# Two-layer graph network (normalised adjacency layer, then masked attention layer) as one hand-synchronised five-engine pipeline over eight batches

A Trainium2 kernel in raw Bass, reviewed for correctness before it was run.

## The reference

~~~python
import numpy as np
import jax
import jax.numpy as jnp
def _softmax(x, axis=-1):
    return jax.nn.softmax(x, axis=axis)
def _gelu(x):
    return jax.nn.gelu(x, approximate=True)
def _silu(x):
    return jax.nn.silu(x)
def _sigmoid(x):
    return jax.nn.sigmoid(x)
def _layernorm(x, axis=-1, eps=1e-05):
    m = jnp.mean(x, axis=axis, keepdims=True)
    v = jnp.var(x, axis=axis, keepdims=True)
    return (x - m) / jnp.sqrt(v + eps)
def _scatter_add(tgt, idx, src, axis=0):
    return tgt.at[idx].add(src)
def _segment_sum(src, seg, n):
    return jax.ops.segment_sum(src, seg, n)
kernel_name = 'mk_adj_preln_d2_adj_r2_0f9d6b'
def setup_inputs(seed: int=0):
    np.random.seed(seed)
    _w = jnp.asarray
    def _rec_inputs():
        import jax
        import jax.numpy as jnp
        _gk = jax.random.key(seed)
        x = -0.0003929 + 0.9999 * jax.random.normal(jax.random.fold_in(_gk, 1), (8, 1024, 256), jnp.float32)
        _w = (1.0 + jnp.arange(1024, dtype=jnp.float32)) ** (-0.5)
        _w = _w / _w.mean()
        _pij = jnp.clip(0.00195312 * _w[:, None] * _w[None, :], 0.0, 1.0)
        _a = jax.random.uniform(jax.random.fold_in(_gk, 2), (1024, 1024)) < _pij
        _a = jnp.logical_or(_a, jnp.swapaxes(_a, -1, -2))
        _a = jnp.logical_or(_a, jnp.eye(1024, dtype=bool))
        _af = _a.astype(jnp.float32)
        _af = _af * jax.random.uniform(jax.random.fold_in(_gk, 3), (1024, 1024), jnp.float32, 0.05, 1)
        adj = _af
        return (x, adj)
    x, adj = _rec_inputs()
    def _L0_gnn_setup():
        import jax, jax.numpy as jnp
        import numpy as np
        B, N, F_IN, F_OUT = (16, 1024, 256, 256)
        key = jax.random.key(seed)
        k1, k2, k3 = jax.random.split(key, 3)
        x = jax.random.normal(k1, (B, N, F_IN), dtype=jnp.float32)
        adj = jax.random.uniform(k2, (N, N), dtype=jnp.float32)
        bound = np.sqrt(6.0 / F_OUT)
        weight = jax.random.uniform(k3, (F_IN, F_OUT), dtype=jnp.float32, minval=-bound, maxval=bound)
        bias = jnp.zeros((F_OUT,), dtype=jnp.float32)
        return {'x': x, 'adj': adj, 'weight': weight, 'bias': bias}
    _L0_gnn_all = _L0_gnn_setup()
    _L0_gnn_in = {k: v for k, v in _L0_gnn_all.items() if k in ('weight', 'bias')}
    del _L0_gnn_all
    def _L1_gnn_setup():
        import jax, jax.numpy as jnp
        import numpy as np
        ALPHA = 0.2
        key = jax.random.key(seed)
        k0, k1, k2, k3 = jax.random.split(key, 4)
        B, N, C, F = (64, 512, 256, 256)
        x = jax.random.normal(k0, (B, N, C), dtype=jnp.float32)
        W = jax.random.normal(k1, (C, F), dtype=jnp.float32) * (1.414 / np.sqrt(C + F))
        a = jax.random.normal(k2, (2 * F, 1), dtype=jnp.float32) * (1.414 / np.sqrt(2 * F + 1))
        beta = jnp.ones((1,), dtype=jnp.float32)
        mask = (jax.random.uniform(k3, (N, N)) < 0.3).astype(jnp.float32)
        return {'x': x, 'W': W, 'a': a, 'beta': beta, 'mask': mask}
    _L1_gnn_all = _L1_gnn_setup()
    _L1_gnn_in = {k: v for k, v in _L1_gnn_all.items() if k in ('W', 'a', 'beta')}
    del _L1_gnn_all
    return {'x': x, 'adj': adj, 'L0_gnn_weight': _L0_gnn_in['weight'], 'L0_gnn_bias': _L0_gnn_in['bias'], 'L1_gnn_W': _L1_gnn_in['W'], 'L1_gnn_a': _L1_gnn_in['a'], 'L1_gnn_beta': _L1_gnn_in['beta']}
def reference(x, adj, L0_gnn_weight, L0_gnn_bias, L1_gnn_W, L1_gnn_a, L1_gnn_beta):
    import jax
    import jax.numpy as jnp
    def _L0_gnn_ref(x, adj, weight, bias):
        import jax, jax.numpy as jnp
        import numpy as np
        B, N, F_IN, F_OUT = (16, 1024, 256, 256)
        deg = adj.sum(axis=1)
        deg_inv_sqrt = jnp.where(deg > 0, jax.lax.rsqrt(deg), 0.0)
        norm_adj = adj * deg_inv_sqrt[:, None] * deg_inv_sqrt[None, :]
        support = jnp.einsum('bni,io->bno', x, weight)
        output = jnp.einsum('nm,bmo->bno', norm_adj, support)
        return output + bias
    def _L1_gnn_ref(x, W, a, beta, mask):
        import jax, jax.numpy as jnp
        import numpy as np
        ALPHA = 0.2
        F_ = W.shape[1]
        h = jnp.einsum('bnc,cf->bnf', x, W)
        a1, a2 = (a[:F_, 0], a[F_:, 0])
        s1 = jnp.einsum('bnf,f->bn', h, a1)
        s2 = jnp.einsum('bnf,f->bn', h, a2)
        e = jax.nn.leaky_relu(s1[:, :, None] + s2[:, None, :], negative_slope=ALPHA)
        e = e * mask[None, :, :]
        att = jax.nn.softmax(e, axis=2)
        h_prime = jnp.einsum('bij,bjf->bif', att, h)
        return jax.nn.elu(h_prime + beta * h)
    h = jnp.maximum(_layernorm(x, axis=-1), 0.0)
    x = x + _L0_gnn_ref(h, adj, L0_gnn_weight, L0_gnn_bias)
    h = jnp.maximum(_layernorm(x, axis=-1), 0.0)
    x = x + _L1_gnn_ref(h, L1_gnn_W, L1_gnn_a, L1_gnn_beta, adj)
    return x
_drawn_inputs = setup_inputs
def setup_inputs(seed=0):
    import zlib
    import numpy as np
    out = dict(_drawn_inputs(seed))
    spreads = {'L0_gnn_bias': (0.0, 0.1)}
    factors = {'L1_gnn_a': 8.0}
    for name, (base, spread) in spreads.items():
        noise = np.random.default_rng([zlib.crc32(name.encode()), seed]).standard_normal(out[name].shape)
        drawn = base * np.exp(spread * noise) if base else spread * noise
        out[name] = jnp.asarray(drawn.astype(out[name].dtype))
    for name, factor in factors.items():
        out[name] = (out[name] * factor).astype(out[name].dtype)
    return out
~~~

## The kernel

A first version; none has passed the check yet.

The kernel keeps the adjacency resident in SBUF, in fp32 rows and as a scaled, transposed fp16 high/low pair. It streams eight batches through both layers. Each trip of `run` finishes batch b-1, does attention for batch b, and does layer 0 plus the second norm for batch b+1.

Large products use three fp16 matmuls on high/low halves to stay near fp32 accuracy. Leaky ReLU is folded into `relu(4z)+z`, `beta*h` into the diagonal of the unnormalised attention, and row sums into the scale of the final ELU. All ordering uses counting semaphores, and the middle six trips run as a register loop of two trips per pass.

~~~python
from contextlib import ExitStack
import concourse.bass as bass
from concourse import mybir
ALU = mybir.AluOpType
ACT = mybir.ActivationFunctionType
AX = mybir.AxisListType
F32 = mybir.dt.float32
F16 = mybir.dt.float16
P = 128
B, N, C = 8, 1024, 256
NT = N // P
CT = C // P
HALF = 512
NK = N // HALF
TK = HALF // P
GROUPS = NK * CT
EPS = 1e-5
SLOPE = 0.2
ADJ_SCALE = 8.0
W_SCALE = 16.0
LOWEST = -3.0e38
RING = 4
ELU_RING = 2
ADJ_CUTS = 4
CUT = N // ADJ_CUTS
PAIRS = 3
def two_layers(nc, x, adj, w0, bias, w1, a, beta, out):
    with ExitStack() as ctx:
        def sb(name, shape, dt):
            return ctx.enter_context(nc.sbuf_tensor(name, shape, dt))
        def sem(name):
            return ctx.enter_context(nc.semaphore(name))
        adj_rows = sb("adj_rows", [P, NT, N], F32)
        adjT_hi = sb("adjT_hi", [P, NT, N], F16)
        adjT_lo = sb("adjT_lo", [P, NT, N], F16)
        xin = sb("xin", [P, 2, NT, C], F32)
        xmid = sb("xmid", [P, 2, NT, C], F32)
        h_f32 = sb("h_f32", [P, NT, C], F32)
        h1_hi = sb("h1_hi", [P, NT, C], F16)
        h1_lo = sb("h1_lo", [P, NT, C], F16)
        h2_hi = sb("h2_hi", [P, 2, NT, C], F16)
        h2_lo = sb("h2_lo", [P, 2, NT, C], F16)
        u_hi = sb("u_hi", [P, CT, HALF], F16)
        u_lo = sb("u_lo", [P, CT, HALF], F16)
        v_hi = sb("v_hi", [P, CT, HALF], F16)
        v_lo = sb("v_lo", [P, CT, HALF], F16)
        pT_hi = sb("pT_hi", [P, NK, NT, HALF], F16)
        pT_lo = sb("pT_lo", [P, NK, NT, HALF], F16)
        score = sb("score", [P, RING, N], F32)
        s2_rows = sb("s2_rows", [P, N], F32)
        elu_neg = sb("elu_neg", [P, ELU_RING, C], F32)
        elu_pos = sb("elu_pos", [P, ELU_RING, C], F32)
        ident = sb("ident", [P, P], F32)
        ones = sb("ones", [P, P], F32)
        bias_rows = sb("bias_rows", [P, C], F32)
        w0_hi = sb("w0_hi", [P, CT, C], F16)
        w0_lo = sb("w0_lo", [P, CT, C], F16)
        w1_hi = sb("w1_hi", [P, CT, C], F16)
        w1_lo = sb("w1_lo", [P, CT, C], F16)
        wa_rows = sb("wa_rows", [P, 2, C], F32)
        beta_col = sb("beta_col", [P, 1], F32)
        a_cols = sb("a_cols", [P, 2 * CT], F32)
        neg_half = sb("neg_half", [P, NT], F32)
        deg = sb("deg", [P, NT], F32)
        deg_pos = sb("deg_pos", [P, NT], F32)
        dinv = sb("dinv", [P, NT], F32)
        dinv_out = sb("dinv_out", [P, NT], F32)
        st1 = sb("st1", [P, NT, 6], F32)
        mv1 = sb("mv1", [P, NT, 2], F32)
        ve1 = sb("ve1", [P, NT], F32)
        rs1 = sb("rs1", [P, NT], F32)
        sc1 = sb("sc1", [P, NT], F32)
        mr1 = sb("mr1", [P, NT], F32)
        sh1 = sb("sh1", [P, NT], F32)
        st2 = sb("st2", [P, NT, 6], F32)
        mv2 = sb("mv2", [P, NT, 2], F32)
        ve2 = sb("ve2", [P, NT], F32)
        sc2 = sb("sc2", [P, NT], F32)
        mr2 = sb("mr2", [P, NT], F32)
        sh2 = sb("sh2", [P, NT], F32)
        s1_col = sb("s1_col", [P, 2, NT], F32)
        s1_col4 = sb("s1_col4", [P, 2, NT], F32)
        s2_col = sb("s2_col", [P, NT], F32)
        dots_out = sb("dots_out", [P, C], F32)
        max5 = sb("max5", [P, NT], F32)
        neg_max = sb("neg_max", [P, NT], F32)
        row_sum = sb("row_sum", [P, 2, NT], F32)
        beta_sum = sb("beta_sum", [P, NT], F32)
        sum_scaled = sb("sum_scaled", [P, NT], F32)
        inv_sum = sb("inv_sum", [P, 2, NT], F32)
        w0_raw = score[:, 0, 0:CT * C].rearrange("p (k c) -> p k c", k=CT)
        w1_raw = score[:, 0, CT * C:2 * CT * C].rearrange("p (k c) -> p k c", k=CT)
        w1T = score[:, 1, 0:CT * C].rearrange("p (k c) -> p k c", k=CT)
        a_wide = score[:, 1, CT * C:CT * C + 4 * P].rearrange("p (k c) -> p k c", k=2 * CT)
        mix_ps = ctx.enter_context(nc.psum_tensor("mix_ps", [P, 2, HALF], F32))
        proj_ps = ctx.enter_context(nc.psum_tensor("proj_ps", [P, TK, C], F32))
        tr_ps = ctx.enter_context(nc.psum_tensor("tr_ps", [P, 2, N], F32))
        small_loaded = sem("small_loaded")
        adj_loaded = [sem(f"adj_loaded_{cut}") for cut in range(ADJ_CUTS)]
        x_loaded = [sem(f"x_loaded_{parity}") for parity in range(2)]
        out_stored = [[sem(f"out_stored_{parity}_{k}") for k in range(NK)] for parity in range(2)]
        consts = sem("consts")
        wide_made, wT_tr, wT_made, wa_done, wa_made = map(sem, ("wide_made", "wT_tr", "wT_made", "wa_done", "wa_made"))
        w_split, w_scaled, deg_made, dinv_made = map(sem, ("w_split", "w_scaled", "deg_made", "dinv_made"))
        adjT_tr, adjT_hi_made, adjT_lo_made = map(sem, ("adjT_tr", "adjT_hi_made", "adjT_lo_made"))
        bn1, stats1, norm1_step, norm1, h1_made, h1_hi_made, h1_split, biased = map(
            sem, ("bn1", "stats1", "norm1_step", "norm1", "h1_made", "h1_hi_made", "h1_split", "biased"))
        u_done, u_hi_made, u_split, p0_done, x1_made = map(sem, ("u_done", "u_hi_made", "u_split", "p0_done", "x1_made"))
        bn2, stats2, norm2_step, norm2, h2_made, h2_hi_made, h2_split = map(
            sem, ("bn2", "stats2", "norm2_step", "norm2", "h2_made", "h2_hi_made", "h2_split"))
        dots, dots4, s2_diag, s2_done, s2_made = map(sem, ("dots", "dots4", "s2_diag", "s2_done", "s2_made"))
        relu_made, leaky, masked, neg_max_made, exp_made, beta_made, p_made = map(
            sem, ("relu_made", "leaky", "masked", "neg_max_made", "exp_made", "beta_made", "p_made"))
        p_tr, pT_hi_made, pT_split = map(sem, ("p_tr", "pT_hi_made", "pT_split"))
        v_done, v_hi_made, v_split, p1_done = map(sem, ("v_done", "v_hi_made", "v_split", "p1_done"))
        scaled, inv_made = map(sem, ("scaled", "inv_made"))
        elu_exp, elu_relu, elu_low, elu_sum, out_made = map(sem, ("elu_exp", "elu_relu", "elu_low", "elu_sum", "out_made"))
        adj_cols = adj.rearrange("(t p) m -> p t m", p=P)
        x_rows = x.rearrange("b (t p) c -> b p t c", p=P)
        out_rows = out.rearrange("b (t p) c -> b p t c", p=P)
        def wait(eng, semaphore, value):
            if not isinstance(value, int) or value > 0:
                eng.wait_ge(semaphore, value)
        passed = sem("passed")
        def wait_first(eng, semaphore, value):
            if not isinstance(value, int):
                eng.wait_ge(semaphore, value)
                eng.sem_inc(passed, 1)
            elif value > 0:
                eng.wait_ge(semaphore, value)
        def bank_end(t):
            return t // 2 * 2 + 2
        def of(rows, batch):
            if isinstance(batch, int):
                return rows[batch]
            return rows[bass.ds(batch, 1)].rearrange("o p t c -> p (o t) c")
        def iterations(eng, run):
            run(-1, -1, 0)
            run(0, 0, 0)
            with eng.Fori(0, PAIRS) as q:
                run(q * 2 + 1, 1, q)
                run(q * 2 + 2, 2, q)
            run(B - 1, B - 1, 0)
            run(B, B, 0)
        def has_prev(s): return s >= 1
        def has_attn(s): return 0 <= s < B
        def has_next(s): return s < B - 1
        block = ctx.enter_context(nc.Block())
        @block.sync
        def _(sp):
            for cut in range(ADJ_CUTS):
                sp.dma_start(adj_rows[:, :, cut * CUT:(cut + 1) * CUT],
                             adj_cols[:, :, cut * CUT:(cut + 1) * CUT]).then_inc(adj_loaded[cut], 16)
            def load(b, s):
                wait(sp, x1_made, NT * (b - 1))
                sp.dma_start(xin[:, s % 2], of(x_rows, b)).then_inc(x_loaded[s % 2], 16)
            def store(b, s):
                for k in range(NK):
                    sp.wait_ge(out_made, ELU_RING + NT * b + TK * (k + 1))
                    sp.dma_start(of(out_rows, b)[:, k * TK:(k + 1) * TK],
                                 xmid[:, s % 2, k * TK:(k + 1) * TK]).then_inc(out_stored[s % 2][k], 16)
            load(0, 0)
            load(1, 1)
            load(2, 2)
            with sp.Fori(0, 2) as q:
                for c in range(2):
                    load(q * 2 + c + 3, c + 3)
                    store(q * 2 + c, c)
            load(7, 7)
            for b in range(4, B):
                store(b, b)
            for parity in range(2):
                for k in range(NK):
                    sp.wait_ge(out_stored[parity][k], 16 * (B // 2))
        @block.gpsimd
        def _(pool):
            pool.memset(elu_neg[:], 0.0).then_inc(out_made, ELU_RING)
            pool.memset(ident[:], 0.0).then_inc(consts, 1)
            pool.memset(ones[:], 1.0).then_inc(consts, 1)
            pool.memset(neg_half[:], -0.5).then_inc(consts, 1)
            pool.wait_ge(consts, 3)
            pool.affine_select(out=ident[:], in_=ident[:], compare_op=ALU.not_equal, fill=1.0, base=0,
                               pattern=[[-1, P]], channel_multiplier=1).then_inc(consts, 1)
            pool.wait_ge(deg_made, NT)
            pool.tensor_scalar(deg_pos[:], deg[:], 0.0, None, ALU.is_gt).then_inc(dinv_made, 1)
            pool.tensor_scalar(dinv_out[:], deg[:], 1.2e-38, None, ALU.max).then_inc(dinv_made, 1)
            pool.wait_ge(dinv_made, 2)
            pool.tensor_tensor(dinv[:], dinv_out[:], neg_half[:], ALU.pow).then_inc(dinv_made, 1)
            pool.wait_ge(dinv_made, 3)
            pool.tensor_tensor(dinv[:], dinv[:], deg_pos[:], ALU.mult).then_inc(dinv_made, 1)
            pool.wait_ge(dinv_made, 4)
            pool.tensor_scalar(dinv_out[:], dinv[:], 1.0 / (ADJ_SCALE * W_SCALE), None, ALU.mult).then_inc(dinv_made, 1)
            def norm_1(bb, k):
                t = slice(k * TK, (k + 1) * TK)
                n = 4 * (NK * bb + k)
                wait_first(pool, stats1, NT * bb + TK * (k + 1))
                pool.tensor_scalar(ve1[:, t], mv1[:, t, 1], EPS, None, ALU.add).then_inc(norm1_step, 1)
                pool.wait_ge(norm1_step, n + 1)
                pool.tensor_tensor(rs1[:, t], ve1[:, t], neg_half[:, t], ALU.pow).then_inc(norm1_step, 1)
                pool.wait_ge(norm1_step, n + 2)
                pool.tensor_tensor(sc1[:, t], rs1[:, t], dinv[:, t], ALU.mult).then_inc(norm1_step, 1)
                pool.wait_ge(norm1_step, n + 3)
                pool.tensor_tensor(mr1[:, t], mv1[:, t, 0], sc1[:, t], ALU.mult).then_inc(norm1_step, 1)
                wait_first(pool, norm1_step, n + 4)
                pool.tensor_scalar(sh1[:, t], mr1[:, t], -1.0, None, ALU.mult).then_inc(norm1, 1)
            def norm_2(bb, k):
                t = slice(k * TK, (k + 1) * TK)
                n = 3 * (NK * bb + k)
                wait_first(pool, stats2, NT * bb + TK * (k + 1))
                pool.tensor_scalar(ve2[:, t], mv2[:, t, 1], EPS, None, ALU.add).then_inc(norm2_step, 1)
                pool.wait_ge(norm2_step, n + 1)
                pool.tensor_tensor(sc2[:, t], ve2[:, t], neg_half[:, t], ALU.pow).then_inc(norm2_step, 1)
                pool.wait_ge(norm2_step, n + 2)
                pool.tensor_tensor(mr2[:, t], mv2[:, t, 0], sc2[:, t], ALU.mult).then_inc(norm2_step, 1)
                wait_first(pool, norm2_step, n + 3)
                pool.tensor_scalar(sh2[:, t], mr2[:, t], -1.0, None, ALU.mult).then_inc(norm2, 1)
            def split_1(bb, k):
                for t in range(k * TK, (k + 1) * TK):
                    if t == 0:
                        wait(pool, u_done, GROUPS * bb)
                    wait_first(pool, h1_made, NT * bb + t + 1)
                    pool.tensor_copy(h1_hi[:, t], h_f32[:, t]).then_inc(h1_hi_made, 1)
                    pool.wait_ge(h1_hi_made, NT * bb + t + 1)
                    pool.tensor_tensor(h1_lo[:, t], h_f32[:, t], h1_hi[:, t], ALU.subtract).then_inc(h1_split, 1)
            def split_2(bb, s, k):
                for t in range(k * TK, (k + 1) * TK):
                    if t == 0:
                        wait(pool, v_done, GROUPS * (bb - 1))
                    wait_first(pool, h2_made, NT * bb + t + 1)
                    pool.tensor_copy(h2_hi[:, s % 2, t], h_f32[:, t]).then_inc(h2_hi_made, 1)
                    pool.wait_ge(h2_hi_made, NT * bb + t + 1)
                    pool.tensor_tensor(h2_lo[:, s % 2, t], h_f32[:, t], h2_hi[:, s % 2, t], ALU.subtract).then_inc(h2_split, 1)
            def add_bias(bb, s):
                for t in range(NT):
                    pool.wait_ge(h1_made, NT * bb + t + 1)
                    pool.tensor_tensor(xin[:, s % 2, t], xin[:, s % 2, t], bias_rows[:], ALU.add).then_inc(biased, 1)
            def output(bb, s, k):
                for t in range(k * TK, (k + 1) * TK):
                    pool.wait_ge(elu_low, NT * bb + t + 1)
                    pool.tensor_tensor(xmid[:, s % 2, t], xmid[:, s % 2, t], elu_neg[:, t % ELU_RING], ALU.add).then_inc(elu_sum, 1)
                    pool.wait_ge(elu_sum, NT * bb + t + 1)
                    pool.tensor_tensor(xmid[:, s % 2, t], xmid[:, s % 2, t], elu_pos[:, t % ELU_RING], ALU.add).then_inc(out_made, 1)
            def run(b, s, q):
                if has_next(s):
                    norm_1(b + 1, 0)
                    norm_1(b + 1, 1)
                if has_prev(s):
                    output(b - 1, s - 1, 0)
                if has_next(s):
                    split_1(b + 1, 0)
                    split_1(b + 1, 1)
                    add_bias(b + 1, s + 1)
                if has_prev(s):
                    output(b - 1, s - 1, 1)
                if has_next(s):
                    norm_2(b + 1, 0)
                    split_2(b + 1, s + 1, 0)
                    norm_2(b + 1, 1)
                    split_2(b + 1, s + 1, 1)
            pool.wait_ge(dinv_made, 5)
            pool.wait_ge(small_loaded, 16 * 5)
            iterations(pool, run)
        @block.scalar
        def _(act):
            act.dma_start(w0_raw, w0.rearrange("(k p) c -> p k c", p=P)).then_inc(small_loaded, 16)
            act.dma_start(w1_raw, w1.rearrange("(k p) c -> p k c", p=P)).then_inc(small_loaded, 16)
            act.dma_start(a_cols[:], a.rearrange("(k p) o -> p (k o)", p=P), allow_slow_non_contiguous=True).then_inc(small_loaded, 16)
            act.dma_start(bias_rows[:], bias.rearrange("(o c) -> o c", o=1).broadcast_to([P, C])).then_inc(small_loaded, 16)
            act.dma_start(beta_col[:], beta.rearrange("(o c) -> o c", o=1).broadcast_to([P, 1])).then_inc(small_loaded, 16)
            act.wait_ge(small_loaded, 16 * 5)
            act.activation(w0_hi[:], w0_raw, ACT.Copy, scale=W_SCALE).then_inc(w_scaled, 1)
            act.activation(w1_hi[:], w1_raw, ACT.Copy, scale=W_SCALE).then_inc(w_scaled, 1)
            for m in range(NT):
                act.wait_ge(adjT_tr, m + 1)
                act.activation(adjT_hi[:, m], tr_ps[:, m % 2], ACT.Copy, scale=ADJ_SCALE).then_inc(adjT_hi_made, 1)
            def norm_relu_1(bb, s, k):
                act.wait_ge(norm1, NK * bb + k + 1)
                for t in range(k * TK, (k + 1) * TK):
                    act.activation(h_f32[:, t], xin[:, s % 2, t], ACT.Relu, bias=sh1[:, t:t + 1],
                                   scale=sc1[:, t:t + 1]).then_inc(h1_made, 1)
            def norm_relu_2(bb, s, k):
                act.wait_ge(norm2, NK * bb + k + 1)
                for t in range(k * TK, (k + 1) * TK):
                    act.wait_ge(h1_split, NT * bb + t + 1)
                    act.activation(h_f32[:, t], xmid[:, s % 2, t], ACT.Relu, bias=sh2[:, t:t + 1],
                                   scale=sc2[:, t:t + 1]).then_inc(h2_made, 1)
            def keep_s2(b, s):
                wait(act, leaky, NT * b)
                act.wait_ge(s2_done, b + 1)
                act.activation(s2_rows[:], tr_ps[:, s % 2], ACT.Copy).then_inc(s2_made, 1)
            def relu(b, s, t):
                if t == 0:
                    act.wait_ge(dots4, NK * b + NK)
                    act.wait_ge(s2_made, b + 1)
                wait(act, p_tr, NT * b + t + 1 - RING)
                act.activation(score[:, t % RING], s2_rows[:], ACT.Relu, bias=s1_col4[:, s % 2, t:t + 1],
                               scale=4.0).then_inc(relu_made, 1)
            def exp(b, s, t):
                act.wait_ge(neg_max_made, NT * b + t + 1)
                act.activation(score[:, t % RING], score[:, t % RING], ACT.Exp, bias=neg_max[:, t:t + 1],
                               scale=SLOPE, accum_out=row_sum[:, s % 2, t:t + 1]).then_inc(exp_made, 1)
            def hi_pT(b, s, t):
                k = t // TK
                if t % TK == 0:
                    wait(act, v_done, GROUPS * (b - 1) + CT * (k + 1))
                act.wait_ge(p_tr, NT * b + t + 1)
                act.activation(pT_hi[:, k, :, (t % TK) * P:(t % TK + 1) * P],
                               tr_ps[:, (s + t + 1) % 2].rearrange("p (j i) -> p j i", j=NT),
                               ACT.Copy).then_inc(pT_hi_made, 1)
            def hi_u(bb, g):
                wait(act, p0_done, NT * bb + TK * (g // CT))
                act.wait_ge(u_done, GROUPS * bb + g + 1)
                act.activation(u_hi[:, g % CT], mix_ps[:, g % 2], ACT.Copy).then_inc(u_hi_made, 1)
            def hi_v(bb, g):
                wait(act, p1_done, NT * bb + TK * (g // CT))
                act.wait_ge(v_done, GROUPS * bb + g + 1)
                act.activation(v_hi[:, g % CT], mix_ps[:, g % 2], ACT.Copy).then_inc(v_hi_made, 1)
            def elu(bb, s, k):
                act.wait_ge(inv_made, NK * bb + k + 1)
                for t in range(k * TK, (k + 1) * TK):
                    act.wait_ge(out_made, ELU_RING + NT * bb + t + 1 - ELU_RING)
                    act.wait_ge(p1_done, NT * bb + bank_end(t))
                    inv = inv_sum[:, s % 2, t:t + 1]
                    act.activation(elu_neg[:, t % ELU_RING], proj_ps[:, t % TK], ACT.Exp, scale=inv).then_inc(elu_exp, 1)
                    act.activation(elu_pos[:, t % ELU_RING], proj_ps[:, t % TK], ACT.Relu, scale=inv).then_inc(elu_relu, 1)
            def run(b, s, q):
                if has_prev(s):
                    elu(b - 1, s - 1, 0)
                if has_attn(s):
                    keep_s2(b, s)
                    relu(b, s, 0)
                    relu(b, s, 1)
                if has_next(s):
                    norm_relu_1(b + 1, s + 1, 0)
                for t in range(NT):
                    if has_attn(s):
                        exp(b, s, t)
                        if t + 2 < NT:
                            relu(b, s, t + 2)
                        if t >= 1:
                            hi_pT(b, s, t - 1)
                    if t == 0 and has_next(s):
                        norm_relu_1(b + 1, s + 1, 1)
                    if t in (0, 1) and has_prev(s):
                        hi_v(b - 1, 2 + t)
                    if t == 3 and has_prev(s):
                        elu(b - 1, s - 1, 1)
                    if t == 5 and has_next(s):
                        norm_relu_2(b + 1, s + 1, 0)
                    if t in (2, 3, 4, 5) and has_next(s):
                        hi_u(b + 1, t - 2)
                    if t in (6, 7) and has_attn(s):
                        hi_v(b, t - 6)
                if has_attn(s):
                    hi_pT(b, s, NT - 1)
                if has_next(s):
                    norm_relu_2(b + 1, s + 1, 1)
            act.wait_ge(dinv_made, 5)
            iterations(act, run)
        @block.tensor
        def _(pe):
            def product(dst, left, right, first, last):
                pe.matmul(dst, left[0], right[0], start=first, stop=False)
                pe.matmul(dst, left[0], right[1], start=False, stop=False)
                return pe.matmul(dst, left[1], right[0], start=False, stop=last)
            pe.wait_ge(consts, 4)
            pe.wait_ge(small_loaded, 16 * 5)
            for k in range(CT):
                for f in range(CT):
                    mm = pe.transpose(proj_ps[:, f, k * P:(k + 1) * P], w1_raw[:, k, f * P:(f + 1) * P], ident[:])
            mm.then_inc(wT_tr, 1)
            pe.wait_ge(wT_made, 1)
            pe.wait_ge(wide_made, 4)
            for i in range(2):
                for f in range(CT):
                    mm = pe.matmul(proj_ps[:, 2 + i], a_wide[:, i * CT + f], w1T[:, f], start=f == 0, stop=f == CT - 1)
            mm.then_inc(wa_done, 1)
            for m in range(NT):
                pe.wait_ge(adj_loaded[m * P // CUT], 16)
                if m >= 2:
                    pe.wait_ge(adjT_lo_made, m - 1)
                for n in range(NT):
                    mm = pe.transpose(tr_ps[:, m % 2, n * P:(n + 1) * P], adj_rows[:, n, m * P:(m + 1) * P], ident[:])
                mm.then_inc(adjT_tr, 1)
            def mix_u(bb, g):
                k, c = g // CT, g % CT
                cols = slice(c * P, (c + 1) * P)
                rows = slice(k * HALF, (k + 1) * HALF)
                for m in range(NT):
                    if g == 0:
                        pe.wait_ge(h1_split, NT * bb + m + 1)
                    mm = product(mix_ps[:, g % 2], (h1_hi[:, m, cols], h1_lo[:, m, cols]),
                                 (adjT_hi[:, m, rows], adjT_lo[:, m, rows]), m == 0, m == NT - 1)
                mm.then_inc(u_done, 1)
            def mix_v(bb, s, g):
                k, c = g // CT, g % CT
                cols = slice(c * P, (c + 1) * P)
                pe.wait_ge(pT_split, NT * bb + TK * (k + 1))
                for m in range(NT):
                    if g == 0:
                        pe.wait_ge(h2_split, NT * bb + m + 1)
                    mm = product(mix_ps[:, g % 2], (h2_hi[:, s % 2, m, cols], h2_lo[:, s % 2, m, cols]),
                                 (pT_hi[:, k, m], pT_lo[:, k, m]), m == 0, m == NT - 1)
                mm.then_inc(v_done, 1)
            def project(left_hi, left_lo, w_hi, w_lo, i, done):
                rows = slice(i * P, (i + 1) * P)
                for c in range(CT):
                    mm = product(proj_ps[:, i], (left_hi[:, c, rows], left_lo[:, c, rows]),
                                 (w_hi[:, c], w_lo[:, c]), c == 0, c == CT - 1)
                mm.then_inc(done, 1)
            def project_u(bb, s, k):
                pe.wait_ge(u_split, GROUPS * bb + CT * (k + 1))
                for i in range(TK):
                    if k == 1:
                        pe.wait_ge(x1_made, NT * bb + bank_end(i))
                    elif s >= 2:
                        pe.wait_ge(elu_relu, NT * (bb - 2) + TK + bank_end(i))
                    else:
                        wait(pe, x1_made, NT * (bb - 1) + TK + bank_end(i))
                    project(u_hi, u_lo, w0_hi, w0_lo, i, p0_done)
            def project_v(bb, s, k):
                pe.wait_ge(v_split, GROUPS * bb + CT * (k + 1))
                for i in range(TK):
                    if k == 1:
                        pe.wait_ge(elu_relu, NT * bb + bank_end(i))
                    elif s < B - 1:
                        pe.wait_ge(x1_made, NT * (bb + 1) + TK + bank_end(i))
                    else:
                        pe.wait_ge(elu_relu, NT * (bb - 1) + TK + bank_end(i))
                    project(v_hi, v_lo, w1_hi, w1_lo, i, p1_done)
            def spread_s2(b, s):
                wait(pe, pT_split, NT * b - 1)
                for t in range(NT):
                    pe.wait_ge(s2_diag, NT * b + t + 1)
                    mm = pe.matmul(tr_ps[:, s % 2, t * P:(t + 1) * P], ones[:], h_f32[:, t, 0:P], start=True, stop=True)
                mm.then_inc(s2_done, 1)
            def transpose_p(b, s, t):
                if t == 1:
                    pe.wait_ge(s2_made, b + 1)
                else:
                    wait(pe, pT_split, NT * b + t - 1 if t else NT * b)
                pe.wait_ge(p_made, NT * b + t + 1)
                for j in range(NT):
                    mm = pe.transpose(tr_ps[:, (s + t + 1) % 2, j * P:(j + 1) * P],
                                      score[:, t % RING, j * P:(j + 1) * P], ident[:])
                mm.then_inc(p_tr, 1)
            def run(b, s, q):
                if has_prev(s):
                    project_v(b - 1, s - 1, 0)
                if has_attn(s):
                    spread_s2(b, s)
                for t in range(NT):
                    if t in (0, 1) and has_prev(s):
                        pe.wait_ge(v_split, GROUPS * (b - 1) + t + 1)
                        mix_v(b - 1, s - 1, 2 + t)
                    if t in (2, 3) and has_next(s):
                        if has_prev(s):
                            pe.wait_ge(v_split, GROUPS * (b - 1) + t + 1)
                        else:
                            wait(pe, u_split, GROUPS * b + t + 1)
                        mix_u(b + 1, t - 2)
                    if t in (4, 5) and has_next(s):
                        pe.wait_ge(u_split, GROUPS * (b + 1) + t - 3)
                        mix_u(b + 1, t - 2)
                    if t in (6, 7) and has_attn(s):
                        if has_next(s):
                            pe.wait_ge(u_split, GROUPS * (b + 1) + t - 3)
                        else:
                            pe.wait_ge(v_split, GROUPS * (b - 1) + t - 3)
                        mix_v(b, s, t - 6)
                    if t == 2 and has_prev(s):
                        project_v(b - 1, s - 1, 1)
                    if t == 4 and has_next(s):
                        project_u(b + 1, s + 1, 0)
                    if t == 6 and has_next(s):
                        project_u(b + 1, s + 1, 1)
                    if has_attn(s):
                        transpose_p(b, s, t)
            pe.wait_ge(adjT_lo_made, NT)
            pe.wait_ge(w_split, 2)
            pe.wait_ge(wa_made, 1)
            iterations(pe, run)
        @block.vector
        def _(dve):
            dve.wait_ge(small_loaded, 16 * 5)
            dve.wait_ge(consts, 4)
            for i in range(2 * CT):
                dve.tensor_scalar(a_wide[:, i], ones[:], a_cols[:, i:i + 1], None, ALU.mult).then_inc(wide_made, 1)
            dve.wait_ge(wT_tr, 1)
            dve.tensor_copy(w1T, proj_ps[:, 0:CT]).then_inc(wT_made, 1)
            dve.wait_ge(w_scaled, 2)
            dve.scalar_tensor_tensor(w0_lo[:], w0_raw, W_SCALE, w0_hi[:], ALU.mult, ALU.subtract).then_inc(w_split, 1)
            dve.scalar_tensor_tensor(w1_lo[:], w1_raw, W_SCALE, w1_hi[:], ALU.mult, ALU.subtract).then_inc(w_split, 1)
            dve.wait_ge(wa_done, 1)
            dve.tensor_copy(wa_rows[:], proj_ps[:, 2:4]).then_inc(wa_made, 1)
            for m in range(NT):
                dve.wait_ge(adjT_hi_made, m + 1)
                dve.scalar_tensor_tensor(adjT_lo[:, m], tr_ps[:, m % 2], ADJ_SCALE, adjT_hi[:, m], ALU.mult,
                                         ALU.subtract).then_inc(adjT_lo_made, 1)
            for cut in range(ADJ_CUTS):
                dve.wait_ge(adj_loaded[cut], 16)
            for t in range(NT):
                dve.reduce_sum(deg[:, t:t + 1], adj_rows[:, t], AX.X).then_inc(deg_made, 1)
            def stats_1(bb, s, q):
                dve.wait_ge(x_loaded[s % 2], (q + s // 2) * 16 + 16)
                for t in range(NT):
                    dve.bn_stats(st1[:, t], xin[:, s % 2, t]).then_inc(bn1, 1)
                for t in range(NT):
                    wait_first(dve, bn1, NT * bb + t + 1)
                    dve.bn_aggr(mv1[:, t], st1[:, t]).then_inc(stats1, 1)
            def x1_stats_2(bb, s, q, k):
                tiles = range(k * TK, (k + 1) * TK)
                wait(dve, out_stored[s % 2][k], (q + s // 2) * 16)
                for t in tiles:
                    dve.wait_ge(biased, NT * bb + t + 1)
                    dve.wait_ge(p0_done, NT * bb + bank_end(t))
                    dve.scalar_tensor_tensor(xmid[:, s % 2, t], proj_ps[:, t % TK], dinv_out[:, t:t + 1],
                                             xin[:, s % 2, t], ALU.mult, ALU.add).then_inc(x1_made, 1)
                for t in tiles:
                    dve.wait_ge(x1_made, NT * bb + t + 1)
                    dve.bn_stats(st2[:, t], xmid[:, s % 2, t]).then_inc(bn2, 1)
                for t in tiles:
                    wait_first(dve, bn2, NT * bb + t + 1)
                    dve.bn_aggr(mv2[:, t], st2[:, t]).then_inc(stats2, 1)
            def dots_2(bb, s, k):
                tiles = range(k * TK, (k + 1) * TK)
                for t in tiles:
                    wait(dve, dots, 2 * (NT * bb + t) - 1)
                    dve.wait_ge(h2_made, NT * bb + t + 1)
                    dve.tensor_tensor_reduce(dots_out[:], h_f32[:, t], wa_rows[:, 0], 1.0, 0.0, ALU.mult,
                                             ALU.add, s1_col[:, s % 2, t:t + 1]).then_inc(dots, 1)
                    dve.wait_ge(h2_split, NT * bb + t + 1)
                    dve.tensor_tensor_reduce(h_f32[:, t], h_f32[:, t], wa_rows[:, 1], 1.0, 0.0, ALU.mult,
                                             ALU.add, s2_col[:, t:t + 1]).then_inc(dots, 1)
                for t in tiles:
                    dve.wait_ge(dots, 2 * (NT * bb + t + 1))
                    dve.tensor_scalar(h_f32[:, t, 0:P], ident[:], s2_col[:, t:t + 1], None, ALU.mult).then_inc(s2_diag, 1)
                dve.tensor_scalar(s1_col4[:, s % 2, k * TK:(k + 1) * TK], s1_col[:, s % 2, k * TK:(k + 1) * TK],
                                  4.0, None, ALU.mult).then_inc(dots4, 1)
            def score_max(b, s, t):
                dve.wait_ge(relu_made, NT * b + t + 1)
                dve.scalar_tensor_tensor(score[:, t % RING], s2_rows[:], s1_col[:, s % 2, t:t + 1], score[:, t % RING],
                                         ALU.add, ALU.add).then_inc(leaky, 1)
                wait_first(dve, leaky, NT * b + t + 1)
                dve.tensor_tensor_reduce(score[:, t % RING], score[:, t % RING], adj_rows[:, t], 1.0, LOWEST, ALU.mult,
                                         ALU.max, max5[:, t:t + 1]).then_inc(masked, 1)
                dve.wait_ge(masked, NT * b + t + 1)
                dve.tensor_scalar(neg_max[:, t:t + 1], max5[:, t:t + 1], -SLOPE, None, ALU.mult).then_inc(neg_max_made, 1)
            def add_beta(b, s, t):
                dve.wait_ge(exp_made, NT * b + t + 1)
                dve.tensor_scalar(beta_sum[:, t:t + 1], row_sum[:, s % 2, t:t + 1], beta_col[:, 0:1], None,
                                  ALU.mult).then_inc(beta_made, 1)
                dve.wait_ge(beta_made, NT * b + t + 1)
                diag = score[:, t % RING, t * P:(t + 1) * P]
                dve.scalar_tensor_tensor(diag, ident[:], beta_sum[:, t:t + 1], diag, ALU.mult, ALU.add).then_inc(p_made, 1)
            def invert_sums(b, s, k):
                t = slice(k * TK, (k + 1) * TK)
                dve.tensor_scalar(sum_scaled[:, t], row_sum[:, s % 2, t], W_SCALE, None, ALU.mult).then_inc(scaled, 1)
                dve.wait_ge(scaled, NK * b + k + 1)
                dve.reciprocal(inv_sum[:, s % 2, t], sum_scaled[:, t]).then_inc(inv_made, 1)
            def lo_pT(b, s, t):
                k = t // TK
                cols = slice((t % TK) * P, (t % TK + 1) * P)
                dve.wait_ge(pT_hi_made, NT * b + t + 1)
                dve.scalar_tensor_tensor(pT_lo[:, k, :, cols], tr_ps[:, (s + t + 1) % 2].rearrange("p (j i) -> p j i", j=NT),
                                         1.0, pT_hi[:, k, :, cols], ALU.mult, ALU.subtract).then_inc(pT_split, 1)
            def lo_u(bb, g):
                dve.wait_ge(u_hi_made, GROUPS * bb + g + 1)
                dve.scalar_tensor_tensor(u_lo[:, g % CT], mix_ps[:, g % 2], 1.0, u_hi[:, g % CT],
                                         ALU.mult, ALU.subtract).then_inc(u_split, 1)
            def lo_v(bb, g):
                dve.wait_ge(v_hi_made, GROUPS * bb + g + 1)
                dve.scalar_tensor_tensor(v_lo[:, g % CT], mix_ps[:, g % 2], 1.0, v_hi[:, g % CT],
                                         ALU.mult, ALU.subtract).then_inc(v_split, 1)
            def elu_neg_part(bb, k):
                for t in range(k * TK, (k + 1) * TK):
                    dve.wait_ge(elu_relu, NT * bb + t + 1)
                    dve.tensor_scalar(elu_neg[:, t % ELU_RING], elu_neg[:, t % ELU_RING], 1.0, -1.0, ALU.min, ALU.add).then_inc(elu_low, 1)
            def run(b, s, q):
                if has_next(s):
                    stats_1(b + 1, s + 1, q)
                if has_prev(s):
                    elu_neg_part(b - 1, 0)
                if has_attn(s):
                    score_max(b, s, 0)
                for t in range(NT):
                    if has_attn(s):
                        if t + 1 < NT:
                            score_max(b, s, t + 1)
                        add_beta(b, s, t)
                        if t >= 1:
                            lo_pT(b, s, t - 1)
                        if t == 4:
                            invert_sums(b, s, 0)
                    if t in (0, 1) and has_prev(s):
                        lo_v(b - 1, 2 + t)
                    if t == 3 and has_prev(s):
                        elu_neg_part(b - 1, 1)
                    if t == 6 and has_next(s):
                        dots_2(b + 1, s + 1, 0)
                    if t in (2, 3, 4, 5) and has_next(s):
                        lo_u(b + 1, t - 2)
                    if t in (6, 7) and has_attn(s):
                        lo_v(b, t - 6)
                    if t == 4 and has_next(s):
                        x1_stats_2(b + 1, s + 1, q, 0)
                    if t == 6 and has_next(s):
                        x1_stats_2(b + 1, s + 1, q, 1)
                if has_attn(s):
                    invert_sums(b, s, 1)
                    lo_pT(b, s, NT - 1)
                if has_next(s):
                    dots_2(b + 1, s + 1, 1)
            dve.wait_ge(wa_made, 1)
            dve.wait_ge(dinv_made, 5)
            iterations(dve, run)
_INS = ["x", "adj", "L0_gnn_weight", "L0_gnn_bias", "L1_gnn_W", "L1_gnn_a", "L1_gnn_beta"]
def kernel(**inputs):
    import numpy as np
    import concourse.bacc as bacc
    from concourse.bass_utils import run_bass_kernel_spmd
    nc = bacc.Bacc("TRN2", target_bir_lowering=False, num_devices=1)
    arrays, args = {}, []
    for name in _INS:
        a = np.ascontiguousarray(inputs[name])
        arrays["in_" + name] = a
        args.append(nc.dram_tensor("in_" + name, a.shape, mybir.dt.from_np(a.dtype), kind="ExternalInput").ap())
    args.append(nc.dram_tensor("out_x", inputs["x"].shape, F32, kind="ExternalOutput").ap())
    two_layers(nc, *args)
    r = run_bass_kernel_spmd(nc, [arrays], core_ids=[0])
    return r.results[0]["out_x"]
~~~

## The check

The check is the build for the chip, then a run in the instruction-level simulator with its race detector on. The run must end, and the outputs must be finite and agree with the reference within bounds. The ways it can end:

A. it passes
B. a data race: two accesses to the same memory (SBUF, PSUM or DRAM) that nothing orders, a PSUM bank conflict among them
C. a semaphore race: a wait that different increments can meet, or an increment or clear that is not ordered with a wait and can change what the wait sees
D. deadlock or hang: instructions wait on each other for ever, whether the build finds the cycle, the simulator stops, or the run times out
E. NaN or inf turns up in an output or on the way
F. wrong values: finite, but they differ from the reference by more than the check allows
G. a read of memory that was never written or still holds another tile's data, or an access out of bounds
H. the build refuses the kernel: no space, an operand or instruction that the hardware rules do not allow, or a check of the builder such as low-precision accumulation
I. the chip stops the program with an error

## The review, before the run

**Space.** The SBUF tensors come to about 207,200 bytes per partition: `adj_rows` 32 KiB, the `adjT` and `pT` pairs 32 KiB each, `xin`, `xmid` and `score` 16 KiB each, then the rest. The Trainium skill's SBUF page gives about 208 KiB usable, so this fits narrowly. PSUM takes 2+2+4 banks, exactly eight.

**mix_ps.** The order is v2, v3 of b-1, then u0..u3 of b+1, then v0, v1 of b. Each group waits for the low-half split of the group two before it. The first trips give `GROUPS * b + t + 1` = -1 and 0, which are skipped. Safe.

**proj_ps.** Two tiles share a bank, and readers and writers both wait to `bank_end`. `project_u(.,0)` waits `elu_relu, NT * (bb - 2) + TK + bank_end(i)`, or `x1_made` for the first two batches. `project_v(.,0)` waits for batch bb+1's `x1_made`, or `elu_relu` of batch 6 at the end. Safe.

**tr_ps.** `spread_s2` takes slot s%2, last used by tile 6 of the previous batch, and waits `NT * b - 1`. Tile 0 waits `NT * b`, tile 1 waits `s2_made`, and later tiles wait `NT * b + t - 1`. ACT reads before DVE through `pT_hi_made`. Safe.

**h_f32.** It holds h1, h2, the dot product and the s2 diagonal in turn. The transitions are ordered by `h1_split`, `h2_split`, `dots`, and `s2_done` through `keep_s2`. The second dot overwrites a tile that the first dot reads with no wait on `dots` between them. That is a same-engine write after read. `dots_out` has its wait, `2 * (NT * bb + t) - 1`.

**score ring.** Slot 0 of batch b waits `p_tr` ≥ 8b-3, which is tile 4 of batch b-1. The staged weights in slots 0 and 1 are consumed through `wT_tr`, `w_split` and `wa_done` before the first `relu`. Safe.

**xin, xmid.** `load(b)` waits `x1_made` ≥ 8(b-1), so batch b-2 is finished. `x1_stats_2` waits `(q + s // 2) * 16`: 16 for batches 2 and 3, 48 for batch 7. This matches the stores. Each parity and half has its own DMA semaphore, never with two stores in flight.

**elu ring.** The memset seeds `out_made` with 2. Tile t therefore waits for the output of tile t-2. Safe.

**pT, u, v, h1, h2 reuse.** The guards are `v_done` with `CT * (k + 1)`, `p0_done`, `p1_done`, `u_done`, and `v_done` ≥ 4(bb-1) for the double-buffered h2. Safe.

**Deadlock.** Traced trip by trip. At t=2, `mix_u` needs `h1_split`, whose h1 comes from ACT at t=0. At t=4, ACT `hi_u(2)` needs `project_u(0)`, which PE issues before `transpose_p(4)`. At t=5, `norm_relu_2` needs statistics that DVE made at t=4. SP issues `store(p)` after `load(p+3)`, whose x1 belongs to the trip before. No cycle found; trips -1, 7 and 8 also close.

**Same-engine reads after writes.** `bn1`, `bn2`, `leaky`, `masked`, `beta_made`, `scaled`, `norm1_step`, `h1_hi_made` and `elu_sum` are all waited for.

**Numerics.** `dinv` ≥ 0 passes through the ReLU. The factor 8·16 is removed by `dinv_out`, and 16 by `sum_scaled`. The mask multiplies before the maximum, so zeros take part as in the reference. Exponents stay near or below 0. The fp16 ranges are comfortable, and the dropped low·low term is around 2^-22.

**Least trust.** The register-valued waits deserve it. `wait_first` adds an increment of `passed` after only some of them, which suggests a builder restriction. The dynamic waits before `tensor_tensor_reduce` in `dots_2` lack it. `passed` reaches about 288 from two engines, but nothing waits on it. Builder acceptance of `pow` on GpSimd, `then_inc` by 2 and the size-1 rearranges also rests on the interface.

A 56%, B 10%, C 3%, D 5%, E 1%, F 8%, G 2%, H 13%, I 2%

Forecast: A.

## The result

The version passed the check.

## Why

The version passed. No earlier try and no run with a part left out is shown, so the ordering below is read from the code. Each slip named is not run.

**proj_ps.** A bank holds two [128, 256] fp32 tiles.
- PE must stay off the whole bank while ACT or DVE reads either tile. Hence `dve.wait_ge(p0_done, NT * bb + bank_end(t))`, the matching `p1_done` wait in `elu`, and `bank_end(i)` on PE's side. Waiting for `t + 1` would let DVE read the even tile while PE writes the odd one.
- The Trainium skill's PSUM page says a matmul that starts a group clears the written-bits of the whole bank in the quadrants it writes, which here are all four. `project` finishes one tile's accumulation before the next tile's `start`. Swapping the loops over tile and `c` would make partial sums be overwritten.

**tr_ps.** Batch s puts the s2 rows in slot s%2 and tile t in slot (s+t+1)%2.
- The s2 slot was last used by tile 6 of the previous batch, so `wait(pe, pT_split, NT * b - 1)` is enough.
- Tile 0 takes tile 7's slot and waits `NT * b`. One less there would leave the order after DVE's last `lo_pT` to DVE's program order, through the waits on `s2_diag` and `p_made`.
- Tile 1 reuses the s2 slot and waits `s2_made`.

**xmid and its stores.** `(q + s // 2) * 16` must count the earlier stores of one parity and half.
- Batch 7 is reached with q = 2 and s = 3 inside `x1_stats_2`. That gives 48, the stores of batches 1, 3 and 5.
- With 32, DVE could overwrite batch 5 before its store ended.
- Each parity and half has its own semaphore, and the next store on it comes after the wait for the one before, so one store's partial increments cannot fill another's count.

**h_f32.** The tile holds h1, then h2, then the second product, then the s2 diagonal.
- ACT writes h2 after `act.wait_ge(h1_split, NT * bb + t + 1)`.
- DVE overwrites h2 after `h2_split`, and builds the diagonal after `dots`.
- ACT starts the next h1 after `keep_s2` has waited for `s2_done`. Moving `norm_relu_1` ahead of `keep_s2` would drop that order.

**ELU ring.** The memset adds 2 to `out_made`, and tile t waits for 8bb + t + 1. So 8bb + t - 1 outputs exist, which ends with tile t-2, the previous owner of the slot.

**No cycle.** The tightest knot is at t = 4.
- ACT's `hi_u` for group 2 waits for `project_u(., 0)`. PE issues that before `transpose_p` of tile 4.
- That projection needs the second ELU half of batch b-1, which ACT issues at t = 3.
- The ring of two needs DVE's `elu_neg_part` at t = 3 and then Pool's `output`. `elu_neg_part` waits for the ELU half's own `elu_relu`, which arrives tile by tile, and the DVE steps of t = 3 placed before it wait for ACT work placed before that ELU half.

**Numbers.**
- `relu(4z) + z` is five times the leaky ReLU at slope 0.2, and `scale=SLOPE` removes the five.
- `dinv` is not negative, so it passes through the ReLU.
- The factor 8·16 leaves through `dinv_out`, and 16 through `sum_scaled`.

**Not settled.** The pass shows neither the numerical margin nor what `sem_inc(passed, 1)` is for. It does not tell whether every wait is needed.

## On a chip

A chip run would still have to show that the engines' own arithmetic keeps the result within bounds: the Trainium skill's ScalarE page reports up to 165 ULP measured for `Exp`, and nothing shown covers `ALU.pow` or the fp32-to-fp16 copy on GpSimd. Nothing shown says how close the simulator's engine timing, or its rules for one instruction overtaking another on the same engine, come to silicon.

## The review in hindsight

The forecast was right. The step that decided it was to follow each shared buffer to its last reader and compare that reader's count with the wait. Examples are `p_tr` ≥ 8b-3 for the score ring, 48 for batch 7's stores, and tile t-2 for the ELU ring. The deadlock trace also followed code order on each engine.

There are real gaps. For `proj_ps` the review closed the bank conflict through `bank_end` but never asked whether one tile's `start` clears its neighbour's accumulation in the shared bank. The loop order in `project` answers that. It also says nothing of operand orientation, such as `adj_rows[:, n, m * P:(m + 1) * P]` against the reference's `nm,bmo->bno`, though wrong values got 8%.

The place given least trust, the register-valued waits, did no harm. The dynamic waits in `dots_2` without `passed` were accepted. The review names the builder's acceptance, which the code alone could not decide, as an open matter, and that fits its 13% for H. It ties its 10% for B to no one hazard.

## What to carry to other kernels

In a hand-synchronised pipeline, write down for each reused slot its last reader on each engine, turn that into a count, and compare it with the wait at the first, a middle and the last trip. Where two tiles share a PSUM bank, check two things apart: that waits cover the whole bank, and that one accumulation group ends before the next one starts there. Check that DMAs which can be in flight together do not share a semaphore, unless the wait is for the sum of them all, as with `small_loaded`: a DMA's increments up to sixteen do not all arrive at once.
